# A change to a kernel

A Trainium2 kernel in raw Bass. Each change is traced through the code before it is run; then its result is given, and at the end why.

## The kernel

This version passes the check below. Parts that the changes do not touch are left out, as marked.

~~~python
from contextlib import ExitStack
import numpy as np
import concourse.bass as bass
from concourse import mybir
def program(nc, x, src, dst, edge_attr, pp_W1, pp_b1, pp_W2, pp_b2, pi_W1, pi_b1, pi_W2, pi_b2, pi_W3,
            ii_W1, ii_b1, ii_W2, ii_b2, out, u_tab, v_tab, loc_tab):
    f32, i32, u32, bf16 = mybir.dt.float32, mybir.dt.int32, mybir.dt.uint32, mybir.dt.bfloat16
    ALU, ACT, AX = mybir.AluOpType, mybir.ActivationFunctionType, mybir.AxisListType
    N, D = x.shape
    E, NB = edge_attr.shape
    P = 128
    EPS = 1e-5
    NPP = 50
    NP = N // NPP
    PAIRS = NPP // 2
    CHUNKS = [(q, min(4, PAIRS - q)) for q in range(0, PAIRS, 4)]
    NC = len(CHUNKS)
    HALF = 24
    X_CUTS = [0, 8, 24, 50]
    ON_ACT = (5, 6)
    SHARES = (slice(0, 112), slice(112, NP))
    TILES = 4
    GE = P * TILES
    FULL = E // GE
    PART = (E - FULL * GE) // TILES
    NG = FULL + 1
    RB = 4
    RQ = -(-NG // RB)
    W = P // 3
    BW = 512
    NBLK = -(-N // BW)
    F = NB * D
    FC = F // P
    NBT = TILES * NB
    QT = P // TILES
    UR = 8
    VR = 4
    HR = 4
    BR = 8
    BT = 4
    PIECE = 16
    PIECES = -(-FULL // PIECE)
    LD = 8
    UN = UR
    LOOP_END = NG // UN * UN
    VPR = 4
    assert NP * NPP == N and PART * TILES + FULL * GE == E and F == FC * P and NG <= PIECE * PIECES
    assert 3 * NB <= QT == 32 and UN % BR == 0 and 2 * D == P and RQ <= P
    ctx = ExitStack()
    with ctx:
        def sb(name, shape, dt=f32):
            return ctx.enter_context(nc.sbuf_tensor(name, shape, dt))
        def sem(name):
            return ctx.enter_context(nc.semaphore(name))
        def sems(name, n):
            return [sem(f"{name}{i}") for i in range(n)]
        x_sb = sb("x_sb", [NP, NPP * D])
        basis = sb("basis", [P, NG * NBT])
        src_e = sb("src_e", [P, NG * TILES], i32)
        loc_e = sb("loc_e", [P, NG * TILES])
        dst_e = loc_e[:, :].bitcast(i32)
        base_row = sb("base_row", [1, NG], i32)
        acc_all = sb("acc_all", [P, NBLK * BW])
        acc = acc_all[0:D + 1, :]
        ident = sb("ident", [P, P])
        ident_b = sb("ident_b", [P, P], bf16)
# ... lines 67 to 71 left out
        g_sb = sb("g_sb", [P, FC, D])
        w_out = sb("w_out", [D + 1, D])
        z_bias = sb("z_bias", [P, 1])
        s_bias = sb("s_bias", [P, 1])
# ... lines 76 to 81 left out
        st_sb = sb("st_sb", [P, 2, GE])
        b_parts = sb("b_parts", [P, 2 * PIECE, TILES, QT], bf16)
        b_rest = sb("b_rest", [P, PIECE, TILES, NB])
        bt_sb = sb("bt_sb", [P, BR, P], bf16)
        o_sb = sb("o_sb", [P, 2, FC, GE])
# ... lines 87 to 101 left out
        wt = sb("wt", [D, 3, D])
        a12 = sb("a12", [D, 2, D])
        w3t = sb("w3t", [D, F])
        b2col = sb("b2col", [D, 1])
        pb1col = sb("pb1col", [D, 1])
        b2row = sb("b2row", [1, D])
        uvw = sb("uvw", [P, 2, P])
        stats = sb("stats", [NP, 7, NPP])
        rowst = sb("rowst", [RQ, 5, RB])
        span1 = sb("span1", [1, 1])
        ones1 = sb("ones1", [1, P])
        zero1 = sb("zero1", [P, 1])
        dst_raw = sb("dst_raw", [RQ, RB, GE], i32)
        loc_rows = sb("loc_rows", [RQ, RB, TILES, P], bf16)
        a_t = acc_all[:, 0:PAIRS * NP]
        v_parts = acc_all[0:NP, PAIRS * NP:PAIRS * NP + VPR * 12 * D].bitcast(bf16).rearrange(
            "p (r i w d) -> p r i w d", r=VPR, w=3, d=D)
        h_t = st_sb[:, :, 0:4 * NP]
        u_out = basis[0:NP, 8 * PIECE * NBT:8 * PIECE * NBT + NPP * D].rearrange("p (i d) -> p i d", d=D)
        v_rest = loc_bc[0:NP].rearrange("p r e -> p (r e)").bitcast(f32).rearrange("p (r i d) -> p r i d", r=2, d=D)
        node_area = o_sb[0:NP, :, :, :].rearrange("p a c e -> p (a c e)")
        xn = node_area[:, 0:NPP * D].rearrange("p (i d) -> p i d", d=D)
        bn = node_area[:, NPP * D:NPP * (D + 6)].rearrange("p (i s) -> p i s", s=6)
        spread_ps = ctx.enter_context(nc.psum_tensor("spread_ps", [P, TILES, FC * P], f32))
        bank = [spread_ps[:, i, :] for i in range(TILES)] + [
            ctx.enter_context(nc.psum_tensor(f"bank{i}", [P, 512], f32))[:, :] for i in range(TILES, 8)]
        s_ps = [bank[4][:, 0:2 * P], bank[5][:, 0:2 * P]]
        z_ps, t_ps = bank[6][:, 0:2 * P], bank[6][:, 2 * P:2 * P + TILES * D]
        seg_ps = bank[7][0:D + 1, 0:W]
        blk_ps = bank[7][0:D + 1, :]
        x_in = sems("x_in", len(X_CUTS) - 1)
        w1_in = sem("w1_in")
        w2_in = sem("w2_in")
        weights_in = sem("weights_in")
        padded = sem("padded")
        consts = sem("consts")
        rows_in = sem("rows_in")
        first = sem("first")
        var_made = sem("var_made")
# ... lines 141 to 191 left out
        seg_ready = sem("seg_ready")
        acc_done = sem("acc_done")
        g_idx = sem("g_idx")
        g_rows = sem("g_rows")
# ... lines 196 to 201 left out
        g_z = sem("g_z")
        g_tt = sem("g_tt")
        g_tps = sem("g_tps")
        g_t = sem("g_t")
        g_hot = sem("g_hot")
        g_seg = sem("g_seg")
        acc_ready = sem("acc_ready")
        y_ps = sem("y_ps")
        y_ready = sem("y_ready")
        stored = sem("stored")
        block = ctx.enter_context(nc.Block())
        def nodes_of(c):
            q0, n = CHUNKS[c]
            return slice(2 * q0, 2 * (q0 + n)), 2 * n
        def ld_count(k):
            return 32 * (k // LD + 1)
        V_STORES = [32 * len(range(i, NC, VPR)) for i in range(VPR)]
        N_WEIGHTS = 8
        STEPS = range(NG + 5)
        def has(g):
            return 0 <= g < NG
        @block.sync
        def _(sp):
            xv = x.rearrange("(p i) d -> p (i d)", i=NPP)
            for k, (lo, hi) in enumerate(zip(X_CUTS, X_CUTS[1:])):
                for some in SHARES:
                    sp.dma_start(x_sb[some, lo * D:hi * D], xv[some, lo * D:hi * D]).then_inc(x_in[k], 16)
            edges = edge_attr[0:FULL * GE, :].rearrange("(g p j) b -> p g (j b)", p=P, j=TILES)
            bv = basis[:, :].rearrange("p (g f) -> p g f", f=NBT)
            ids = lambda of: of[0:FULL * GE].rearrange("(g p j) -> p g j", p=P, j=TILES)
            src_to = src_e[:, :].rearrange("p (g j) -> p g j", j=TILES)
            dst_to = dst_e.rearrange("p (g j) -> p g j", j=TILES)
            rest = lambda of: of[FULL * GE:E].rearrange("(p j) -> p j", j=TILES)
            def cut_of(k):
                return slice(k * PIECE, min((k + 1) * PIECE, FULL))
            def load_src(k):
                sp.dma_start(src_to[:, cut_of(k), :], ids(src)[:, cut_of(k), :]).then_inc(ld[k % LD], 16)
            def load_basis(k):
                sp.dma_start(bv[:, cut_of(k), :], edges[:, cut_of(k), :]).then_inc(ld[k % LD], 16)
            def load_last():
                sp.dma_start(src_e[0:PART, FULL * TILES:], rest(src)).then_inc(last_in, 16)
                sp.dma_start(basis[0:PART, FULL * NBT:], edge_attr[FULL * GE:E, :].rearrange(
                    "(p j) b -> p (j b)", j=TILES)).then_inc(last_in, 16)
# ... lines 245 to 263 left out
            load_basis(1)
            u_v = u_tab.rearrange("(p i) d -> p i d", i=NPP)
            v_v = v_tab.rearrange("(p i) w d -> p i (w d)", i=NPP)
            for c in range(NC):
                i, n = nodes_of(c)
                sp.wait_ge(u_ready, c + 1)
                for some in SHARES:
                    sp.dma_start(u_v[some, i, :], u_out[some, i, :]).then_inc(u_stored, 16)
            sp.wait_ge(loc_made, 1)
            sp.dma_start(loc_tab.rearrange("(b q) e -> q b e", b=RB),
                         loc_rows[:, :, :, :].rearrange("q b j p -> q b (j p)")).then_inc(loc_stored, 16)
            for c in range(NC):
                i, n = nodes_of(c)
                sp.wait_ge(v_ready, c + 1)
                for some in SHARES:
                    sp.dma_start(v_v[some, i, :], v_parts[some, c % VPR, 0:n, :, :].rearrange("p i w d -> p i (w d)")
                                 ).then_inc(v_stored[c % VPR], 16)
            sp.wait_ge(base_read, 1)
            sp.wait_ge(flag_ready, 1)
            is_fast = sp.value_load(fast[0:1, 0:1], min_val=0, max_val=1)
            for i in range(VPR):
                sp.wait_ge(v_stored[i], V_STORES[i])
            sp.wait_ge(loc_stored, 16)
            sp.wait_ge(u_stored, 32 * NC)
            with sp.If(is_fast):
                for n in range(NG):
                    if has(n):
                        g = n
                        k = g // PIECE + 2
                        if g % PIECE == 0 and k < PIECES:
                            if k >= LD:
                                sp.wait_ge(part1, k - LD + 1)
                            load_src(k)
                            load_basis(k)
                        if g == (PIECES - 2) * PIECE:
                            load_last()
                        start = sp.value_load(base_row[0:1, g:g + 1], min_val=0, max_val=N - W)
                        if g >= VR:
                            sp.wait_ge(hot_t_ready, g - VR + 1)
                        sp.dma_start(loc_bc[0:3 * W, g % VR, :], loc_tab[g:g + 1, :].to_broadcast(
                            [3 * W, GE])).then_inc(loc_in[g % VR], 16)
                        if g >= VR:
                            sp.wait_ge(s_ready, g - VR + 1)
                        sp.dma_start(v_win[:, g % VR, :], v_tab[bass.ds(start, W), :, :].rearrange("n w d -> w n d")
                                     ).then_inc(v_in[g % VR], 16)
            with sp.Else():
                for k in range(PIECES):
                    if k >= LD:
                        sp.wait_ge(ld[k % LD], ld_count(k - LD))
                    if k >= 2:
                        load_src(k)
                        load_basis(k)
                    sp.dma_start(dst_to[:, cut_of(k), :], ids(dst)[:, cut_of(k), :]).then_inc(cols_in, 16)
                load_last()
                sp.dma_start(dst_e[0:PART, FULL * TILES:], rest(dst)).then_inc(cols_in, 16)
            ov = out.rearrange("(p i) d -> p (i d)", i=NPP)
            cuts = [0, 3, 6, 7]
            for lo, hi in zip(cuts, cuts[1:]):
                cols = slice(lo * 8 * D, min(hi * 8, NPP) * D)
                sp.wait_ge(y_ready, hi)
                for some in SHARES:
                    sp.dma_start(ov[some, cols], x_sb[some, cols]).then_inc(stored, 16)
            sp.wait_ge(stored, 96)
        @block.gpsimd
        def _(pool):
            nc.gpsimd.memset(w1[:], 0.0)
            nc.gpsimd.memset(dst_raw[:, RB - 1, :], N)
            pool.drain().then_inc(padded, 1)
            nc.gpsimd.memset(ident[:], 0.0)
            pool.drain()
            nc.gpsimd.affine_select(out=ident[:], in_=ident[:], compare_op=ALU.not_equal, fill=1.0, base=0,
                                    pattern=[[-1, P]], channel_multiplier=1)
            nc.gpsimd.memset(ones1[:], 1.0)
            nc.gpsimd.memset(zero1[:], 0.0)
            nc.gpsimd.memset(uvw[:], 0.0)
            nc.gpsimd.iota(iota_i[:, 0:1], pattern=[[0, 1]], base=0, channel_multiplier=1)
            pool.drain().then_inc(consts, 1)
            nc.gpsimd.iota(iota_f[:], pattern=[[1, BW]], base=0, channel_multiplier=0,
                           allow_small_or_imprecise_dtypes=True)
            nc.gpsimd.memset(b_parts[:], 0.0)
            nc.gpsimd.memset(t_sb[:], 1.0)
            nc.gpsimd.memset(basis[:, FULL * NBT:], 0.0)
            nc.gpsimd.memset(src_e[:, FULL * TILES:], 0)
            nc.gpsimd.memset(dst_e[:, FULL * TILES:], N)
            pool.drain().then_inc(consts, 1)
            pool.wait_ge(flag_ready, 1)
            is_fast = pool.value_load(fast[0:1, 0:1], min_val=0, max_val=1)
            pool.wait_ge(u_stored, 32 * NC)
            with pool.If(is_fast):
                for g in range(NG):
                    k = g // PIECE
                    if g == FULL:
                        pool.wait_ge(last_in, 32)
                    if g % PIECE == 0:
                        pool.wait_ge(ld[k % LD], ld_count(k))
                    if g >= UR:
                        pool.wait_ge(s_ready, g - UR + 1)
                    for j in range(TILES):
                        pool.indirect_dma_start(
                            out=u_rows[:, g % UR, j, :], out_offset=None, in_=u_tab[:, :],
                            in_offset=bass.IndirectOffsetOnAxis(
                                ap=src_e[:, g * TILES + j:g * TILES + j + 1].bitcast(u32), axis=0),
                        ).then_inc(u_in[g % UR], 16)
            with pool.Else():
                for i in range(VPR):
                    pool.wait_ge(v_stored[i], V_STORES[i])
                v_lines = v_tab.rearrange("n w d -> n (w d)")
                with pool.Fori(0, NG) as g:
                    pool.wait_ge(g_idx, g + 1)
                    pool.sem_inc(held, 1)
                    for j in range(TILES):
                        pool.indirect_dma_start(
                            out=u_rows[:, 0, j, :], out_offset=None, in_=u_tab[:, :],
                            in_offset=bass.IndirectOffsetOnAxis(ap=idx_u[:, j:j + 1].bitcast(u32), axis=0),
                        ).then_inc(g_rows, 16)
                        pool.indirect_dma_start(
                            out=v_rows[:, j, :, :].rearrange("p w d -> p (w d)"), out_offset=None, in_=v_lines,
                            in_offset=bass.IndirectOffsetOnAxis(ap=idx_v[:, j:j + 1].bitcast(u32), axis=0),
                        ).then_inc(g_rows, 16)
        @block.scalar
        def _(act):
# ... lines 385 to 394 left out
            def root(h):
                i = (slice(0, HALF), slice(HALF, NPP))[h]
                act.wait_ge(var_made, h + 1)
                nc.scalar.activation(stats[:, 4, i], stats[:, 3, i], ACT.Sqrt).then_inc(sq_done, 1)
            def norm(c, h):
                act.wait_ge(scales, h + 1)
                i, n = nodes_of(c)
                for k in range(i.start, i.stop):
                    last = nc.scalar.activation(xn[:, k, :], x3[:, k, :], ACT.Identity, bias=stats[:, 6, k:k + 1],
                                                scale=stats[:, 5, k:k + 1])
                last.then_inc(normed_a, 1)
            def relu(c):
                n = CHUNKS[c][1] * NP
                act.wait_ge(ht_ps_ready, c + 1)
                if c >= 2:
                    act.wait_ge(a_ps_ready, c - 1)
                nc.scalar.activation(h_t[:, c % 2, 0:n], bank[c % 2][:, 0:n], ACT.Relu).then_inc(ht_ready, 1)
            def tanh(c):
                q0, n = CHUNKS[c]
                act.wait_ge(a_ps_ready, c + 1)
                nc.scalar.activation(a_t[:, q0 * NP:(q0 + n) * NP], bank[2 + c % 2][:, 0:n * NP], ACT.Tanh,
                                     bias=b1col[:, 0:1]).then_inc(a_ready, 1)
# ... lines 417 to 441 left out
            def v_one(c):
                n = 2 * CHUNKS[c][1]
                act.wait_ge(v_ps_ready, c + 1)
                if c >= VPR:
                    act.wait_ge(v_stored[c % VPR], 32 * (c // VPR))
                nc.scalar.copy(v_parts[:, c % VPR, 0:n, 0, :],
                               bank[c % 4][0:NP, 0:n * D].rearrange("p (i d) -> p i d", d=D)).then_inc(v_first, 1)
            def v_two(c):
                n = 2 * CHUNKS[c][1]
                act.wait_ge(v_rested, c + 1)
                nc.scalar.copy(v_parts[:, c % VPR, 0:n, 1, :], v_rest[:, c % 2, 0:n, :]).then_inc(v_second, 1)
            def places(b):
                return nc.scalar.activation(loc_rows[:, b, :, :].rearrange("q a (j e) -> q a j e", j=TILES),
                                            dst_raw[:, b, :].rearrange("q (a e j) -> q a j e", a=TILES, j=TILES),
                                            ACT.Identity, bias=rowst[:, 4, b:b + 1])
            act.wait_ge(rows_done, 1)
            for c in range(NC + 1):
# ... lines 459 to 464 left out
                if c == RB - 1:
                    act.drain().then_inc(loc_made, 1)
                if c == 1:
                    act.wait_ge(wprep_pe, 4)
# ... lines 469 to 474 left out
            for i in range(VPR):
                act.wait_ge(v_stored[i], V_STORES[i])
            nc.scalar.copy(acc, zero1[0:D + 1, 0:1].to_broadcast([D + 1, NBLK * BW])).then_inc(acc_zero, 1)
            act.wait_ge(flag_ready, 1)
            is_fast = act.value_load(fast[0:1, 0:1], min_val=0, max_val=1)
            def tanh_z(r):
                return nc.scalar.activation(tt_sb[:, r, :], z_ps, ACT.Tanh, bias=z_bias[:, 0:1])
            def copy_t(r):
                return nc.scalar.copy(t_sb[:, r, :, 0:D].rearrange("p (h q) c -> p q h c", h=2),
                                      t_ps.rearrange("p (q h c) -> p q h c", q=2, h=2))
            def copy_st(r):
                tiles = st_sb[:, r, :].rearrange("p (a q j e) -> p j q a e", a=TILES, q=2, j=2)
                for j in range(2):
                    part = slice(j * D, (j + 1) * D)
                    for h in range(2):
                        last = nc.scalar.activation(tiles[h * D:(h + 1) * D, j], s_ps[r][part].rearrange(
                            "p (q a e) -> p q a e", q=2, a=TILES), ACT.Identity, bias=s_bias[part, 0:1])
                return last
# ... lines 493 to 509 left out
            with act.Else():
                with act.Fori(0, NG) as g:
                    act.wait_ge(g_ps, g + 1)
                    copy_st(0)
                    act.drain().then_inc(g_st, 1)
                    act.wait_ge(g_z, g + 1)
                    tanh_z(0).then_inc(g_tt, 1)
# ... lines 517 to 519 left out
        def _(dve):
            x3 = x_sb[:, :].rearrange("p (i d) -> p i d", d=D)
            def bn_stats(i):
                for k in i:
                    last = nc.vector.bn_stats(bn[:, k, :], x3[:, k, :])
                return last
            def variance(h):
# ... lines 527 to 535 left out
                dve.drain()
                nc.vector.tensor_tensor(stats[:, 3, i], stats[:, 2, i], stats[:, 1, i], ALU.add).then_inc(var_made, 1)
                nc.vector.tensor_scalar(stats[:, 0, i], stats[:, 0, i], 0.5, None, ALU.mult)
            def scale(h):
                i = (slice(0, HALF), slice(HALF, NPP))[h]
                dve.wait_ge(sq_done, h + 1)
                nc.vector.reciprocal(stats[:, 5, i], stats[:, 4, i])
                dve.drain()
                nc.vector.scalar_tensor_tensor(out=stats[:, 6, i], in0=stats[:, 0, i], scalar=-1.0,
                                               in1=stats[:, 5, i], op0=ALU.mult, op1=ALU.mult).then_inc(scales, 1)
            def norm(c):
                i, n = nodes_of(c)
                wide = [NP, n, D]
                nc.vector.tensor_tensor(xn[:, i, :], x3[:, i, :], stats[:, 0, i].unsqueeze(2).to_broadcast(wide),
                                        ALU.subtract)
                dve.drain()
                nc.vector.tensor_tensor(xn[:, i, :], xn[:, i, :], stats[:, 5, i].unsqueeze(2).to_broadcast(wide),
                                        ALU.mult).then_inc(normed_v, 1)
            def u_copy(c):
                i, n = nodes_of(c)
                dve.wait_ge(u_ps_ready, c + 1)
                nc.vector.tensor_copy(u_out[:, i, :], bank[4 + c % 2][0:NP, 0:n * D].rearrange(
                    "p (i d) -> p i d", d=D)).then_inc(u_ready, 1)
# ... lines 559 to 586 left out
            dve.wait_ge(rows_in, 48)
            nc.vector.tensor_reduce(out=rowst[:, 0, :], in_=dst_raw[:], axis=AX.X, op=ALU.min)
            dve.drain()
            nc.vector.tensor_scalar(rowst[:, 2, :], rowst[:, 0, :], float(N - W), None, ALU.min)
            u_copy(1)
            dve.drain()
            nc.vector.tensor_reduce(out=rowst[:, 1, :], in_=dst_raw[:], axis=AX.X, op=ALU.max)
            nc.vector.tensor_scalar(rowst[:, 4, :], rowst[:, 2, :], -1.0, None, ALU.mult)
            u_copy(2)
            dve.drain()
            nc.vector.tensor_reduce(
                out=rowst[FULL - (RB - 1) * RQ:FULL - (RB - 1) * RQ + 1, 1, RB - 1:RB],
                in_=dst_raw[FULL - (RB - 1) * RQ:FULL - (RB - 1) * RQ + 1, RB - 1, 0:E - FULL * GE],
                axis=AX.X, op=ALU.max)
            dve.drain()
            nc.vector.tensor_tensor(rowst[:, 3, :], rowst[:, 1, :], rowst[:, 2, :], ALU.subtract
                                    ).then_inc(rows_done, 1)
            nc.vector.tensor_tensor(iota_p[:, 0:1], iota_p[:, 0:1], iota_p[:, 1:2], ALU.subtract)
            u_copy(3)
            dve.wait_ge(consts, 2)
            nc.vector.tensor_scalar(spread[:], iota_f[:, 0:NB].unsqueeze(2).to_broadcast([P, NB, D]),
                                    iota_8[:, 0:1], None, ALU.is_equal).then_inc(made, 1)
            u_copy(4)
            u_copy(5)
            u_copy(6)
            dve.wait_ge(starts_ps, 1)
            nc.vector.tensor_reduce(out=span1[:, 0:1], in_=bank[3][0:1, 0:NG], axis=AX.X, op=ALU.max)
            dve.drain()
            nc.vector.tensor_scalar(fast[:], span1[:, 0:1], float(W), None, ALU.is_lt).then_inc(flag_ready, 1)
            nc.vector.tensor_copy(base_row[:], bank[2][0:1, 0:NG]).then_inc(base_read, 1)
            dve.wait_ge(flag_ready, 1)
            is_fast = dve.value_load(fast[0:1, 0:1], min_val=0, max_val=1)
            def v_less(c):
                n = 2 * CHUNKS[c][1]
                dve.wait_ge(v_first, c + 1)
                if c >= 2:
                    dve.wait_ge(v_ready, c - 1)
                nc.vector.tensor_tensor(v_rest[:, c % 2, 0:n, :], bank[c % 4][0:NP, 0:n * D].rearrange(
                    "p (i d) -> p i d", d=D), v_parts[:, c % VPR, 0:n, 0, :], ALU.subtract).then_inc(v_rested, 1)
            def v_three(c):
                n = 2 * CHUNKS[c][1]
                dve.wait_ge(v_second, c + 1)
                nc.vector.tensor_tensor(v_parts[:, c % VPR, 0:n, 2, :], v_rest[:, c % 2, 0:n, :],
                                        v_parts[:, c % VPR, 0:n, 1, :], ALU.subtract).then_inc(v_ready, 1)
# ... lines 631 to 635 left out
            def products(r):
                return nc.vector.tensor_tensor(
                    o_sb[:, r, :, :].rearrange("p c (j e) -> p j c e", j=TILES),
                    st_sb[:, r, :].rearrange("p (j e) -> p j e", j=TILES).unsqueeze(2).to_broadcast(
                        [P, TILES, FC, P]),
                    spread_ps[:, :, :].rearrange("p j (c e) -> p j c e", c=FC), ALU.mult)
            def span_of(k):
                return min(PIECE, NG - k * PIECE)
            def parts_of(k):
                return b_parts[:, k % 2 * PIECE:k % 2 * PIECE + span_of(k), :, :]
            def rest_of(k):
                return b_rest[:, 0:span_of(k), :, :]
            def basis_of(k):
                return basis[:, k * PIECE * NBT:(k * PIECE + span_of(k)) * NBT].rearrange(
                    "p (g t b) -> p g t b", t=TILES, b=NB)
            def split_first(k):
                dve.wait_ge(ld[k % LD], ld_count(k))
                if k == PIECES - 1:
                    dve.wait_ge(last_in, 32)
                if k >= 2:
                    dve.wait_ge(turned, (k - 1) * (PIECE // BT))
                nc.vector.tensor_copy(parts_of(k)[:, :, :, 0:NB], basis_of(k)).then_inc(part1, 1)
            def split_less(k):
                dve.wait_ge(part1, k + 1)
                nc.vector.tensor_tensor(rest_of(k), basis_of(k), parts_of(k)[:, :, :, 0:NB], ALU.subtract
                                        ).then_inc(part1r, 1)
            def split_second(k):
                dve.wait_ge(part1r, k + 1)
                nc.vector.tensor_copy(parts_of(k)[:, :, :, NB:2 * NB], rest_of(k)).then_inc(part2, 1)
            def split_third(k):
                dve.wait_ge(part2, k + 1)
                nc.vector.tensor_tensor(parts_of(k)[:, :, :, 2 * NB:3 * NB], rest_of(k),
                                        parts_of(k)[:, :, :, NB:2 * NB], ALU.subtract).then_inc(part3, 1)
            def turn(m):
                g = m * BT
                dve.wait_ge(part3, g // PIECE + 1)
                if g >= BR:
                    dve.wait_ge(spread_ready, g - BR + BT)
                nc.vector.transpose(
                    bt_sb[:, g % BR:g % BR + BT, :].rearrange("p g e -> p (g e)"),
                    b_parts[:, g % (2 * PIECE):g % (2 * PIECE) + BT, :, :].rearrange("p g t q -> p (g t q)")
                ).then_inc(turned, 1)
            def places():
                dve.wait_ge(loc_ps, 1)
                for a in range(TILES):
                    last = nc.vector.tensor_copy(loc_e[:, :].rearrange("p (g a) -> p a g", a=TILES)[:, a],
                                                 bank[4 + a][:, 0:NG])
                last.then_inc(loc_ready, 1)
            def pick_t(g):
                dve.wait_ge(loc_in[g % VR], 16 * (g // VR + 1))
                if g >= 2:
                    dve.wait_ge(s_ready, g - 1)
                nc.vector.tensor_scalar(hot_t[:, g % 2, :], loc_bc[0:3 * W, g % VR, :], iota_p[0:3 * W, 0:1], None,
                                        ALU.is_equal).then_inc(hot_t_ready, 1)
            with dve.If(is_fast):
                split_first(0)
                split_less(0)
                split_second(0)
                split_third(0)
                turn(0)
                places()
                pick_t(0)
                for n in STEPS:
                    if n == 4:
                        dve.wait_ge(acc_zero, 1)
                    if has(n - 4):
                        g = n - 4
                        start = dve.value_load(base_row[0:1, g:g + 1], min_val=0, max_val=N - W)
                        window = acc_all[0:D + 1, bass.ds(start, W)]
                        if g >= 1:
                            dve.wait_ge(acc_done, g)
                        dve.wait_ge(seg_ready, g + 1)
                        nc.vector.tensor_tensor(window, window, seg_ps, ALU.add).then_inc(acc_done, 1)
                    k = n // PIECE + 1
                    if k < PIECES:
                        if n % PIECE == 6:
                            split_first(k)
                        if n % PIECE == 8:
                            split_less(k)
                        if n % PIECE == 10:
                            split_second(k)
                        if n % PIECE == 12:
                            split_third(k)
                    if n % BT == 2 and has(n + 2):
                        turn((n + 2) // BT)
                    if has(n + 1):
# ... lines 722 to 732 left out
                            ALU.is_equal).then_inc(hot_ready, 1)
                    if has(n - 1):
                        g = n - 1
                        dve.wait_ge(st_ready, g + 1)
                        if g >= 2:
                            dve.wait_ge(z_ready, g - 1)
                        dve.wait_ge(spread_ready, g + 1)
                        products(g % 2).then_inc(o_ready, 1)
                dve.wait_ge(acc_done, NG)
            with dve.Else():
                for k in range(PIECES - LD, PIECES):
                    dve.wait_ge(ld[k % LD], ld_count(k))
                dve.wait_ge(last_in, 32)
                dve.wait_ge(cols_in, 16 * (PIECES + 1))
                dve.wait_ge(acc_zero, 1)
                dve.sem_inc(g_seg, 1)
                with dve.Fori(0, NG) as g:
                    nc.vector.tensor_copy(idx_u[:], src_e[:, bass.ds(g * TILES, TILES)])
                    nc.vector.tensor_copy(dcur[:], dst_e[:, bass.ds(g * TILES, TILES)])
# ... lines 752 to 758 left out
                    nc.vector.tensor_copy(parts[:, :, 0:NB], values)
                    dve.drain()
                    nc.vector.tensor_scalar(idx_v[:], dcur[:], float(N - 1), None, ALU.min).then_inc(g_idx, 1)
                    nc.vector.tensor_tensor(left, values, parts[:, :, 0:NB], ALU.subtract)
                    dve.drain()
                    nc.vector.tensor_copy(parts[:, :, NB:2 * NB], left)
                    dve.drain()
                    nc.vector.tensor_tensor(parts[:, :, 2 * NB:3 * NB], left, parts[:, :, NB:2 * NB], ALU.subtract)
                    dve.drain()
                    nc.vector.transpose(bt_sb[:, 0, :], parts.rearrange("p t q -> p (t q)")).then_inc(g_turned, 1)
                    dve.wait_ge(g_rows, (g + 1) * (2 * TILES * 16))
                    nc.vector.tensor_tensor(s_sb[:], u_rows[:, 0], v_rows[:, :, 0, :], ALU.add)
                    for w in (2, 1):
                        dve.drain()
                        last = nc.vector.tensor_tensor(s_sb[:], s_sb[:], v_rows[:, :, w, :], ALU.add)
                    last.then_inc(g_s, 1)
                    dve.wait_ge(g_st, g + 1)
# ... lines 776 to 778 left out
                    with dve.Fori(0, NBLK) as blk:
                        dve.wait_ge(g_seg, g * NBLK + blk + 1)
                        for j in range(TILES):
                            last = nc.vector.tensor_scalar(hot_blk[:, j, :], iota_f[:], dhot[:, j:j + 1], None,
                                                           ALU.is_equal)
                        last.then_inc(g_hot, 1)
                        dve.drain()
                        nc.vector.tensor_scalar(dhot[:], dhot[:], -float(BW), None, ALU.add)
                        dve.wait_ge(g_seg, g * NBLK + blk + 2)
                        block_sums = acc_all[0:D + 1, bass.ds(blk * BW, BW)]
                        nc.vector.tensor_tensor(block_sums, block_sums, blk_ps, ALU.add)
                        dve.drain()
            dve.drain().then_inc(acc_ready, 1)
            for c in range(7):
                n = min(8, NPP - 8 * c) * D
                dve.wait_ge(y_ps, c + 1)
                nc.vector.tensor_tensor(x_sb[:, c * 512:c * 512 + n], x_sb[:, c * 512:c * 512 + n],
                                        bank[c][0:NP, 0:n], ALU.add).then_inc(y_ready, 1)
        @block.tensor
        def _(pe):
            TWICE = (slice(0, D), slice(D, P))
            def transposes(c):
                q0, n = CHUNKS[c]
                if c in ON_ACT:
                    pe.wait_ge(normed_a, ON_ACT.index(c) + 1)
                else:
                    pe.wait_ge(normed_v, len([k for k in range(c) if k not in ON_ACT]) + 1)
                if c >= 2:
                    pe.wait_ge(ht_ready, c - 1)
                for q in range(n):
                    last = nc.tensor.transpose(
                        bank[c % 2][:, q * NP:(q + 1) * NP],
                        xn[:, 2 * (q0 + q):2 * (q0 + q) + 2, :].rearrange("p i d -> p (i d)"), ident[0:NP, 0:NP])
                last.then_inc(ht_ps_ready, 1)
            def layer1(c):
                n = CHUNKS[c][1] * NP
                pe.wait_ge(ht_ready, c + 1)
                if c >= 2:
                    pe.wait_ge(a_ready, c - 1)
                if c == 0:
                    pe.wait_ge(w1_in, 48)
                nc.tensor.matmul(bank[2 + c % 2][:, 0:n], w1[:], h_t[:, c % 2, 0:n], start=True,
                                 stop=True).then_inc(a_ps_ready, 1)
            def layer2(c, side, to):
                q0, n = CHUNKS[c]
                for q in range(n):
                    last = nc.tensor.matmul(
                        to[0:NP, q * 2 * D:(q + 1) * 2 * D].rearrange("p (i d) -> p i d", d=D),
                        a_t[:, (q0 + q) * NP:(q0 + q + 1) * NP], uvw[:, :, side * D:(side + 1) * D],
                        start=True, stop=True)
                return last
            def u_rows_of(c):
                pe.wait_ge(a_ready, c + 1)
                if c == 0:
                    pe.wait_ge(wprep_act, 3)
                if c >= 2:
                    pe.wait_ge(u_ready, c - 1)
                layer2(c, 0, bank[4 + c % 2]).then_inc(u_ps_ready, 1)
            def v_rows_of(c):
                if c >= 4:
                    pe.wait_ge(v_rested, c - 3)
                layer2(c, 1, bank[c % 4]).then_inc(v_ps_ready, 1)
# ... lines 841 to 911 left out
            is_fast = pe.value_load(fast[0:1, 0:1], min_val=0, max_val=1)
            def has_group(n, u, lag, first, last_pass):
                if first:
                    return u >= lag
                return not last_pass or n + u - lag < NG
            def sum_v(u):
                for q in range(2):
                    for j in range(2):
                        tile = 2 * q + j
                        nc.tensor.matmul(
                            s_ps[u % 2][TWICE[j], q * P:(q + 1) * P].rearrange("k (a e) -> k a e", a=TILES),
                            v_win[:, u % VR, :],
                            hot_t[:, u % 2, :].rearrange("w (a t e) -> w t a e", a=TILES, t=TILES)[:, tile],
                            start=(q == 0), stop=False)
            def place_rows(rows, r, alone):
                for q in range(2):
                    last = nc.tensor.matmul(s_ps[r][:, q * P:(q + 1) * P],
                                            rows[:, 2 * q:2 * q + 2, :].rearrange("p j k -> p (j k)"), ident[:],
                                            start=alone and q == 0, stop=(q == 1))
                return last
            def spread_basis(r):
                for c in range(FC):
                    for a in range(TILES):
                        q = slice(QT * a, QT * a + 3 * NB)
                        last = nc.tensor.matmul(spread_ps[:, a, c * P:(c + 1) * P],
                                                spread[q, 2 * c:2 * c + 2, :].rearrange("p b k -> p (b k)"),
                                                bt_sb[q, r, :], start=True, stop=True)
                return last
            def z_group(r):
                for c in range(FC):
                    for h in range(2):
                        last = nc.tensor.matmul(z_ps[h * D:(h + 1) * D, 0:2 * P], g_sb[:, c, :],
                                                o_sb[:, r, c, 2 * h * P:(2 * h + 2) * P],
                                                start=(c == 0), stop=(c == FC - 1))
                return last
            def t_transposes(r):
                for q in range(2):
                    last = nc.tensor.transpose(t_ps[:, q * P:(q + 1) * P], tt_sb[:, r, q * P:(q + 1) * P], ident[:])
                return last
            def step(n, u, first, last_pass):
                def of(lag):
                    return has_group(n, u, lag, first, last_pass)
                def seen(lag, more=0):
                    return n + (u - lag + 1 + more)
                if of(0):
                    pe.wait_ge(v_in[u % VR], n * (16 // VR) + 16 * (u // VR + 1))
                    pe.wait_ge(hot_t_ready, seen(0))
                    if of(2):
                        pe.wait_ge(st_ready, seen(2))
                    sum_v(u)
                    pe.wait_ge(u_in[u], n * (64 // UR) + 64)
                    place_rows(u_rows[:, u, :, :], u % 2, False).then_inc(s_ready, 1)
                if of(1):
                    if (u - 1) % BT == 0:
                        pe.wait_ge(turned, (n >> 2) + ((u - 1) // BT + 1))
                    if of(2):
                        pe.wait_ge(o_ready, seen(2))
                    spread_basis((u - 1) % BR).then_inc(spread_ready, 1)
                if of(2):
                    pe.wait_ge(o_ready, seen(2))
                    if of(3):
                        pe.wait_ge(t_ready, seen(3))
                    z_group(u % 2).then_inc(z_ready, 1)
                if of(3):
                    pe.wait_ge(t_ready, seen(3))
                    pe.wait_ge(hot_ready, seen(3))
                    if of(4):
                        pe.wait_ge(acc_done, seen(4))
                    for j in range(TILES):
                        last = nc.tensor.matmul(seg_ps, t_sb[:, (u - 3) % 2, j, :], hot[:, (u - 3) % HR, j, :],
                                                start=(j == 0), stop=(j == TILES - 1))
                    last.then_inc(seg_ready, 1)
                if of(2):
                    pe.wait_ge(tt_ready, seen(2))
                    t_transposes(u % 2).then_inc(t_ps_ready, 1)
            with pe.If(is_fast):
                pe.wait_ge(loc_ready, 1)
                for u in range(UN):
                    step(0, u, True, False)
                with pe.Fori(UN, LOOP_END, UN) as n:
                    for u in range(UN):
                        step(n, u, False, False)
                for n in range(LOOP_END, NG + 5, UN):
                    for u in range(UN):
                        step(n, u, False, True)
            with pe.Else():
                with pe.Fori(0, NG) as g:
                    pe.wait_ge(g_s, g + 1)
                    place_rows(s_sb, 0, True).then_inc(g_ps, 1)
                    pe.wait_ge(g_turned, g + 1)
                    spread_basis(0).then_inc(g_spread, 1)
# ... lines 1003 to 1005 left out
                    t_transposes(0).then_inc(g_tps, 1)
                    pe.wait_ge(g_t, g + 1)
                    pe.sem_inc(held, 1)
                    with pe.Fori(0, NBLK) as blk:
                        pe.wait_ge(g_hot, g * NBLK + blk + 1)
                        for j in range(TILES):
                            last = nc.tensor.matmul(blk_ps, t_sb[:, 0, j, :], hot_blk[:, j, :],
                                                    start=(j == 0), stop=(j == TILES - 1))
                        last.then_inc(g_seg, 1)
            pe.wait_ge(acc_ready, 1)
            nodes = acc[:, 0:N].rearrange("c (p i) -> c i p", i=NPP)
            for c in range(7):
                for i in range(8 * c, min(8 * c + 8, NPP)):
                    for part in (slice(0, D), slice(D, NP)):
                        last = nc.tensor.matmul(bank[c][part, (i - 8 * c) * D:(i - 8 * c + 1) * D],
                                                nodes[:, i, part], w_out[:], start=True, stop=True)
                last.then_inc(y_ps, 1)
NAMES = ["x", "src", "dst", "edge_attr_8"] + ["L0_gnn_" + n for n in (
    "pp_W1", "pp_b1", "pp_W2", "pp_b2", "pi_W1", "pi_b1", "pi_W2", "pi_b2", "pi_W3", "ii_W1", "ii_b1", "ii_W2",
    "ii_b2")]
def kernel(**inputs):
    import concourse.bacc as bacc
    from concourse.bass_utils import run_bass_kernel_spmd
    nc = bacc.Bacc("TRN2", target_bir_lowering=False, num_devices=1)
    arrays = {n: np.ascontiguousarray(inputs[n]) for n in NAMES}
    aps = [nc.dram_tensor(n, arrays[n].shape, mybir.dt.from_np(arrays[n].dtype), kind="ExternalInput").ap()
# ... lines 1032 to 1034 left out
    out = nc.dram_tensor("out", (n_nodes, d), f32, kind="ExternalOutput").ap()
    u_tab = nc.dram_tensor("u_tab", (n_nodes, d), f32).ap()
    v_tab = nc.dram_tensor("v_tab", (n_nodes, 3, d), mybir.dt.bfloat16).ap()
    loc_tab = nc.dram_tensor("loc_tab", (392, 512), mybir.dt.bfloat16).ap()
    program(nc, *aps, out, u_tab, v_tab, loc_tab)
    r = run_bass_kernel_spmd(nc, [arrays], core_ids=[0])
    return r.results[0]["out"]
~~~

## The check

Each version is built for the chip and then run in the instruction-level simulator with its race detector on. The run must end, and the outputs must be finite and agree with the reference within bounds. A version can fail by a data race, a semaphore race, a deadlock, NaN or inf, wrong values, a read of memory that it has not written, or a refusal by the build. The simulator fills memory that was never written with NaN and refuses most reads of bytes that still belong to an earlier tile. The race detector takes semaphore waits and drains, with what follows from them, as order. Queue order serves between TensorE's matmuls and transposes, except in the row-tile case below; on another engine it does not order a compute instruction's write after an earlier compute instruction's read, whatever the distance. It also counts as data races, when nothing orders them, two engines on one PSUM bank and 32-partition quadrant, reads included; two matmuls from different row tiles of one tiling mode into one bank and quadrant; and two Pool instructions in which different Q7 cores both read or both write the same 16 partitions, the cores being counted from each operand's start partition. A wait on an engine's compute instruction covers its earlier compute instructions. Most reads of SBUF or PSUM bytes last written under another tensor's name are refused, padding included.

## Change 1, to the kernel above

~~~diff
--- before.py
+++ after.py
@@ -42,8 +42,15 @@
     PIECES = -(-FULL // PIECE)
     LD = 8
     UN = UR
-    LOOP_END = NG // UN * UN
+    EARLY = N // 5 * 4
+    EPP, LPP = EARLY // NP, (N - EARLY) // NP
+    SLICE = 7
+    BATCHES = -(-EPP // SLICE)
+    LATE_G = NG - 33
+    Y_STEP = LATE_G + 6
+    LOOP_END = Y_STEP // UN * UN
     VPR = 4
+    assert EPP * NP == EARLY and LPP * NP == N - EARLY and LPP == 10 and Y_STEP + 4 * BATCHES < NG + 4
     assert NP * NPP == N and PART * TILES + FULL * GE == E and F == FC * P and NG <= PIECE * PIECES
     assert 3 * NB <= QT == 32 and UN % BR == 0 and 2 * D == P and RQ <= P
     ctx = ExitStack()
@@ -108,7 +115,7 @@
         uvw = sb("uvw", [P, 2, P])
         stats = sb("stats", [NP, 7, NPP])
         rowst = sb("rowst", [RQ, 5, RB])
-        span1 = sb("span1", [1, 1])
+        span1 = sb("span1", [1, 2])
         ones1 = sb("ones1", [1, P])
         zero1 = sb("zero1", [P, 1])
         dst_raw = sb("dst_raw", [RQ, RB, GE], i32)
@@ -128,6 +135,7 @@
         s_ps = [bank[4][:, 0:2 * P], bank[5][:, 0:2 * P]]
         z_ps, t_ps = bank[6][:, 0:2 * P], bank[6][:, 2 * P:2 * P + TILES * D]
         seg_ps = bank[7][0:D + 1, 0:W]
+        y_area = bank[7][0:NP, D:D + SLICE * D]
         blk_ps = bank[7][0:D + 1, :]
         x_in = sems("x_in", len(X_CUTS) - 1)
         w1_in = sem("w1_in")
@@ -208,6 +216,7 @@
         acc_ready = sem("acc_ready")
         y_ps = sem("y_ps")
         y_ready = sem("y_ready")
+        x_again = sem("x_again")
         stored = sem("stored")
         block = ctx.enter_context(nc.Block())
         def nodes_of(c):
@@ -218,6 +227,8 @@
         V_STORES = [32 * len(range(i, NC, VPR)) for i in range(VPR)]
         N_WEIGHTS = 8
         STEPS = range(NG + 5)
+        def slices_of(b):
+            return range(SLICE * b, min(SLICE * b + SLICE, EPP))
         def has(g):
             return 0 <= g < NG
         @block.sync
@@ -285,6 +296,18 @@
                 sp.wait_ge(v_stored[i], V_STORES[i])
             sp.wait_ge(loc_stored, 16)
             sp.wait_ge(u_stored, 32 * NC)
+            def load_x():
+                sides = [(0, EPP, x[0:EARLY, :]), (EPP, NPP, x[EARLY:N, :])]
+                for lo, hi, of in sides:
+                    for some in SHARES:
+                        sp.dma_start(x_sb[some, lo * D:hi * D], of.rearrange("(p i) d -> p (i d)", i=hi - lo)[some, :]
+                                     ).then_inc(x_again, 16)
+            oe = out[0:EARLY, :].rearrange("(p i) d -> p (i d)", i=EPP)
+            ol = out[EARLY:N, :].rearrange("(p i) d -> p (i d)", i=LPP)
+            def store_early(lo, hi):
+                cols = slice(lo * D, hi * D)
+                for some in SHARES:
+                    sp.dma_start(oe[some, cols], x_sb[some, cols]).then_inc(stored, 16)
             with sp.If(is_fast):
                 for n in range(NG):
                     if has(n):
@@ -297,6 +320,11 @@
                             load_basis(k)
                         if g == (PIECES - 2) * PIECE:
                             load_last()
+                        if g == PIECE // 2:
+                            load_x()
+                        if g == NG - 6:
+                            sp.wait_ge(y_ready, 4)
+                            store_early(0, 4 * SLICE)
                         start = sp.value_load(base_row[0:1, g:g + 1], min_val=0, max_val=N - W)
                         if g >= VR:
                             sp.wait_ge(hot_t_ready, g - VR + 1)
@@ -316,14 +344,17 @@
                     sp.dma_start(dst_to[:, cut_of(k), :], ids(dst)[:, cut_of(k), :]).then_inc(cols_in, 16)
                 load_last()
                 sp.dma_start(dst_e[0:PART, FULL * TILES:], rest(dst)).then_inc(cols_in, 16)
-            ov = out.rearrange("(p i) d -> p (i d)", i=NPP)
-            cuts = [0, 3, 6, 7]
-            for lo, hi in zip(cuts, cuts[1:]):
-                cols = slice(lo * 8 * D, min(hi * 8, NPP) * D)
-                sp.wait_ge(y_ready, hi)
+                load_x()
+                sp.wait_ge(y_ready, 4)
+                store_early(0, 4 * SLICE)
+            sp.wait_ge(y_ready, BATCHES)
+            store_early(4 * SLICE, EPP)
+            for b in range(2):
+                cols = slice(b * LPP // 2 * D, (b + 1) * LPP // 2 * D)
+                sp.wait_ge(y_ready, BATCHES + b + 1)
                 for some in SHARES:
-                    sp.dma_start(ov[some, cols], x_sb[some, cols]).then_inc(stored, 16)
-            sp.wait_ge(stored, 96)
+                    sp.dma_start(ol[some, cols], x_sb[some, EPP * D:][:, cols]).then_inc(stored, 16)
+            sp.wait_ge(stored, 128)
         @block.gpsimd
         def _(pool):
             nc.gpsimd.memset(w1[:], 0.0)
@@ -611,6 +642,11 @@
             u_copy(6)
             dve.wait_ge(starts_ps, 1)
             nc.vector.tensor_reduce(out=span1[:, 0:1], in_=bank[3][0:1, 0:NG], axis=AX.X, op=ALU.max)
+            nc.vector.tensor_reduce(out=span1[:, 1:2], in_=bank[2][0:1, LATE_G:NG], axis=AX.X, op=ALU.min)
+            dve.drain()
+            nc.vector.tensor_scalar(span1[:, 1:2], span1[:, 1:2], float(EARLY), float(W), ALU.is_lt, ALU.mult)
+            dve.drain()
+            nc.vector.tensor_tensor(span1[:, 0:1], span1[:, 0:1], span1[:, 1:2], ALU.max)
             dve.drain()
             nc.vector.tensor_scalar(fast[:], span1[:, 0:1], float(W), None, ALU.is_lt).then_inc(flag_ready, 1)
             nc.vector.tensor_copy(base_row[:], bank[2][0:1, 0:NG]).then_inc(base_read, 1)
@@ -687,6 +723,11 @@
                     dve.wait_ge(s_ready, g - 1)
                 nc.vector.tensor_scalar(hot_t[:, g % 2, :], loc_bc[0:3 * W, g % VR, :], iota_p[0:3 * W, 0:1], None,
                                         ALU.is_equal).then_inc(hot_t_ready, 1)
+            def add_early(b):
+                cols = slice(slices_of(b).start * D, slices_of(b).stop * D)
+                dve.wait_ge(y_ps, b + 1)
+                nc.vector.tensor_tensor(x_sb[:, cols], x_sb[:, cols], y_area[:, 0:len(slices_of(b)) * D], ALU.add
+                                        ).then_inc(y_ready, 1)
             with dve.If(is_fast):
                 split_first(0)
                 split_less(0)
@@ -700,12 +741,17 @@
                         dve.wait_ge(acc_zero, 1)
                     if has(n - 4):
                         g = n - 4
-                        start = dve.value_load(base_row[0:1, g:g + 1], min_val=0, max_val=N - W)
+                        start = dve.value_load(base_row[0:1, g:g + 1], min_val=EARLY if g >= LATE_G else 0,
+                                               max_val=N - W)
                         window = acc_all[0:D + 1, bass.ds(start, W)]
                         if g >= 1:
                             dve.wait_ge(acc_done, g)
                         dve.wait_ge(seg_ready, g + 1)
                         nc.vector.tensor_tensor(window, window, seg_ps, ALU.add).then_inc(acc_done, 1)
+                    b = (n - Y_STEP) // 4 - 1
+                    if n >= Y_STEP + 4 and n % 4 == Y_STEP % 4 and b < BATCHES:
+                        dve.wait_ge(x_again, 64)
+                        add_early(b)
                     k = n // PIECE + 1
                     if k < PIECES:
                         if n % PIECE == 6:
@@ -739,6 +785,7 @@
                         dve.wait_ge(spread_ready, g + 1)
                         products(g % 2).then_inc(o_ready, 1)
                 dve.wait_ge(acc_done, NG)
+                dve.drain().then_inc(acc_ready, 1)
             with dve.Else():
                 for k in range(PIECES - LD, PIECES):
                     dve.wait_ge(ld[k % LD], ld_count(k))
@@ -788,12 +835,15 @@
                         block_sums = acc_all[0:D + 1, bass.ds(blk * BW, BW)]
                         nc.vector.tensor_tensor(block_sums, block_sums, blk_ps, ALU.add)
                         dve.drain()
-            dve.drain().then_inc(acc_ready, 1)
-            for c in range(7):
-                n = min(8, NPP - 8 * c) * D
-                dve.wait_ge(y_ps, c + 1)
-                nc.vector.tensor_tensor(x_sb[:, c * 512:c * 512 + n], x_sb[:, c * 512:c * 512 + n],
-                                        bank[c][0:NP, 0:n], ALU.add).then_inc(y_ready, 1)
+                dve.drain().then_inc(acc_ready, 1)
+                dve.wait_ge(x_again, 64)
+                for b in range(BATCHES):
+                    add_early(b)
+            for b in range(2):
+                cols = slice((EPP + b * LPP // 2) * D, (EPP + (b + 1) * LPP // 2) * D)
+                dve.wait_ge(y_ps, BATCHES + b + 1)
+                nc.vector.tensor_tensor(x_sb[:, cols], x_sb[:, cols], bank[b][0:NP, 0:LPP // 2 * D], ALU.add
+                                        ).then_inc(y_ready, 1)
         @block.tensor
         def _(pe):
             TWICE = (slice(0, D), slice(D, P))
@@ -948,6 +998,20 @@
                 for q in range(2):
                     last = nc.tensor.transpose(t_ps[:, q * P:(q + 1) * P], tt_sb[:, r, q * P:(q + 1) * P], ident[:])
                 return last
+            early = acc[:, 0:EARLY].rearrange("c (p i) -> c i p", i=EPP)
+            late = acc[:, EARLY:N].rearrange("c (p i) -> c i p", i=LPP)
+            def y_slice(to, sums):
+                for part in (slice(0, D), slice(D, NP)):
+                    last = nc.tensor.matmul(to[part, :], sums[:, part], w_out[:], start=True, stop=True)
+                return last
+            def y_early(b, r):
+                i = slices_of(b)
+                if r == 0 and b >= 1:
+                    pe.wait_ge(y_ready, b)
+                for k in i[2 * r:2 * r + 2]:
+                    last = y_slice(y_area[:, (k - i.start) * D:(k - i.start + 1) * D], early[:, k, :])
+                    if k == i.stop - 1:
+                        last.then_inc(y_ps, 1)
             def step(n, u, first, last_pass):
                 def of(lag):
                     return has_group(n, u, lag, first, last_pass)
@@ -984,6 +1048,10 @@
                 if of(2):
                     pe.wait_ge(tt_ready, seen(2))
                     t_transposes(u % 2).then_inc(t_ps_ready, 1)
+                if last_pass and Y_STEP <= n + u < Y_STEP + 4 * BATCHES:
+                    if n + u == Y_STEP:
+                        pe.wait_ge(acc_done, LATE_G)
+                    y_early((n + u - Y_STEP) // 4, (n + u - Y_STEP) % 4)
             with pe.If(is_fast):
                 pe.wait_ge(loc_ready, 1)
                 for u in range(UN):
@@ -1012,13 +1080,14 @@
                             last = nc.tensor.matmul(blk_ps, t_sb[:, 0, j, :], hot_blk[:, j, :],
                                                     start=(j == 0), stop=(j == TILES - 1))
                         last.then_inc(g_seg, 1)
+                pe.wait_ge(acc_ready, 1)
+                for b in range(BATCHES):
+                    for r in range(4):
+                        y_early(b, r)
             pe.wait_ge(acc_ready, 1)
-            nodes = acc[:, 0:N].rearrange("c (p i) -> c i p", i=NPP)
-            for c in range(7):
-                for i in range(8 * c, min(8 * c + 8, NPP)):
-                    for part in (slice(0, D), slice(D, NP)):
-                        last = nc.tensor.matmul(bank[c][part, (i - 8 * c) * D:(i - 8 * c + 1) * D],
-                                                nodes[:, i, part], w_out[:], start=True, stop=True)
+            for b in range(2):
+                for i in range(LPP // 2):
+                    last = y_slice(bank[b][0:NP, i * D:(i + 1) * D], late[:, b * LPP // 2 + i, :])
                 last.then_inc(y_ps, 1)
 NAMES = ["x", "src", "dst", "edge_attr_8"] + ["L0_gnn_" + n for n in (
     "pp_W1", "pp_b1", "pp_W2", "pp_b2", "pi_W1", "pi_b1", "pi_W2", "pi_b2", "pi_W3", "ii_W1", "ii_b1", "ii_W2",
~~~

### Trace

1. Hunks in order.
   - Constants: `EARLY`, `EPP`, `LPP`, `SLICE`, `BATCHES`, `LATE_G`, `Y_STEP`; `LOOP_END` shrinks.
   - `span1` gains a column.
   - `y_area` is a view of `bank[7]`, columns D to D+7D.
   - A new semaphore `x_again` and a helper `slices_of`.
   - SP: `load_x` rewrites `x_sb` in a split row layout, `store_early` and late stores write `out`, and `stored` ends at 128.
   - DVE: a late-base test folded into `fast`, `add_early`, `min_val=EARLY` on late windows, `acc_ready` moved into both branches, and a two-batch tail.
   - PE: `y_slice`, `y_early` at the end of late steps, an early pass in the slow branch, and a tail on banks 0 and 1.

2. Numbers. D = 64 from `2 * D == P`, NB = 8 and FC = 4. `loc_tab` has 392 = RB*RQ rows, so RQ = 98 and NG lies in 389..392. The sizes that fit are N = 6250, NP = 125, E = 200000, hence FULL = 390, PART = 80, NG = 391 (the exact input sizes are not printed). Then EARLY = 5000, EPP = 40, LPP = 10, BATCHES = 6, LATE_G = 358, Y_STEP = 364 and LOOP_END = 360. The assert asks 364+24 = 388 < 395, which holds. The device loop runs 8..352, and the Python tail runs n = 360, 368, 376, 384, 392. Steps 360 to 395 use `not last_pass or n + u - lag < NG`, so coverage is complete.

3. Do the fast flag and the late base test work? `bank[2][0:1, 358:391]` is read after `starts_ps`, just as the existing `base_row` copy reads that row. The minimum becomes 42 if below 5000, else 0. It is max'ed into the span, and `is_lt` 42 then gives 0 for a bad case. Each step has a drain before it. `span1[:, 1:2]` is written before it is read. This closes.

4. May `load_x` overwrite `x_sb` while normalisation still reads it? SP reaches it after `u_stored` reaches 32*NC and after the `v_stored` waits. Those rest on every U chunk, hence on every `normed_v`/`normed_a` transpose. The later reader, `add_early`, waits `x_again` at 64, and four DMAs of 16 give 64. Row mapping: early columns come from `x[0:5000]` with i=40, late ones from `x[5000:]` with i=10. The stores use the same split, so values land on their rows. Stored count: two for the first early store, two for the second, four late, 8*16 = 128. It matches.

5. Are the early sums final when PE reads them? At step 364 PE waits `acc_done >= 358`, so groups 0..357 are added. Later windows load with `min_val=EARLY`, a bound that the late base test of step 3 makes true: their columns start at 5000 or above, while `early` covers 0..4999. The operands are disjoint.

6. Batches by hand. b=0 takes slices 0..6: r=0 gives 0,1; r=1 2,3; r=2 4,5; r=3 gives 6 and increments `y_ps`, at step 367. DVE runs `add_early(0)` at n=368. PE step 368 (b=1, r=0) waits `y_ready >= 1`. Before that, PE step 368 has issued the seg matmuls of g=365 and `spread_ready` for g=367, and everything DVE step 368 needs after `add_early` lies in earlier PE work. `add_early(0)` itself needs only `y_ps` and `x_again`. No cycle. b=5 has slices 35..39: r=2 gives 39 and increments at step 386, and DVE takes it at n=388. SP at g=385 waits `y_ready >= 4`, reached at DVE step 380, while group 385 is first needed at `pick_t` in step 384. This is not a deadlock.

7. Which accesses share bank 7? `seg_ps = bank[7][0:65, 0:42]` and `y_area = bank[7][0:125, 64:512]`. The columns are disjoint, but the partitions overlap in quadrants 0, 1 and 2. The Trainium skill's PSUM page says a different address in the same bank and quadrant still collides, and that two different engines there raise `PSUM_COLLISION`. Accumulation is safe: the four seg matmuls are consecutive and every y matmul is a closed group, so cleared bits harm no open sum. The open question is DVE against PE.

8. Step 364 on PE. It waits `acc_done` for group 360 (`seen(4)` = 361), writes `seg_ps` for g=361 and increments `seg_ready` to 362. Then come `pe.wait_ge(tt_ready, seen(2))`, the transposes into bank 6, `pe.wait_ge(acc_done, LATE_G)` (358, already met) and the y matmuls into bank 7. On DVE, the read of `seg_ps` for g=361 happens at n=365: `dve.wait_ge(seg_ready, g + 1)` with 362, then `tensor_tensor(window, window, seg_ps, ...)`. What puts that read before the y matmuls? `acc_done >= 362` would, and PE waits for that at step 365, after them.

9. Could `tt_ready` carry the order? `tt_ready` 363 is the tanh of g=362, fed by `z_ready`, then by `o_ready` of g=362, which DVE makes at n=363. The read in question sits at DVE n=365, later in program order, so this visible chain does not cover it. The ACT fast-branch lines are left out, so no claim is made about further waits there. What the printed names give is tanh behind z and `copy_t` behind the transposes, neither of which needs `acc_done`. Could the read instead be after the y matmuls? It is released by `seg_ready`, attached to the earlier seg matmul, so it is free to overlap them. No order stands either way.

10. The wait `y_ready >= b` at r=0 does not help: `add_early(b-1)` at DVE step s follows the window add of g=s-4, but PE step s has just released g=s-3. The steps r=1, 2, 3 have no such wait at all.

11. The reverse pair. At DVE n=368, the window add of g=364 increments `acc_done` to 365, and `add_early(0)` then reads `y_area`. PE step 368 waits `acc_done` for 365 and writes `seg_ps` for g=365 in bank 7. The `y_ready` wait is only at the end of that step, so this read of bank 7 is also unordered with a PE write to it. It is a second instance of the same fault.

12. Remaining places. In the slow branch `acc_ready` precedes the early batches, and `y_ready` guards each reuse of `y_area` there, so it is ordered. The tail banks 0 and 1 follow `acc_ready`, incremented by a DVE drain after all `products` reads. Output partitions 0:64 and 64:125 start on column tiles, and M = 61 is legal. Each SBUF name is written before its new read.

13. Weighing. Values, counts and progress hold in the printed code. The fault met first is at step 364: the y matmuls write bank 7 while the window add of g=361 may read its quadrants 0 to 2, with no semaphore between them. It recurs at most of the following y steps. The forecast is a data race, through a PSUM bank conflict. The one thing that could overturn it is an unseen ACT wait on `acc_done`.

Verdict before the run: it fails with a data race (chance of passing: 6 in 100).

### Result

The version failed with a data race.

~~~text
PsumBankConflict: PSUM bank conflict (core 0): DVE READ(bank7) and the earlier PE WRITE(bank7) both use PSUM bank 7, partitions 0-31, and nothing orders them: the earlier instruction is PE instruction #13228 and engine DVE is only synchronized with PE instructions through #13223.
Prior Instruction I-28860 :  PE Matmult out=[dt.float32@bank7_set+128:[[512, 64], [1, 64]]] in=[dt.float32@w_out_set:[[64, 65], [1, 64]], dt.float32@acc_all_set+1:[[6656, 65], [40, 64]]] start_tensor_calc=True stop_tensor_calc=True tile_size=(128, 64) tile_position=(0, 0) 
Current Instruction I-26714 : DVE TensorTensor out=[dt.float32@acc_all_set:R[DVE_tmp_26717][[6656, 65], [1, 42]]] in=[dt.float32@acc_all_set:R[DVE_tmp_26717][[6656, 65], [1, 42]], dt.float32@bank7_set:[[512, 65], [1, 42]]] op=AluOpType.add  update:S[acc_done]++1
~~~

## Trying a fix

Step 8 found it: PE #13228 is a y matmul into `bank7` at +128, and the DVE window add reads bank 7 synchronized only through #13223. Every y step needs that add first. Step 11's reverse pair needs `y_ready` before `seg_ps` is rewritten, step 388 included.

~~~diff
--- before.py
+++ after.py
@@ -1042,4 +1042,6 @@
                     if of(4):
                         pe.wait_ge(acc_done, seen(4))
+                    if last_pass and n + u in range(Y_STEP + 4, Y_STEP + 4 * BATCHES + 1, 4):
+                        pe.wait_ge(y_ready, (n + u - Y_STEP) // 4)
                     for j in range(TILES):
                         last = nc.tensor.matmul(seg_ps, t_sb[:, (u - 3) % 2, j, :], hot[:, (u - 3) % HR, j, :],
@@ -1050,6 +1052,5 @@
                     t_transposes(u % 2).then_inc(t_ps_ready, 1)
                 if last_pass and Y_STEP <= n + u < Y_STEP + 4 * BATCHES:
-                    if n + u == Y_STEP:
-                        pe.wait_ge(acc_done, LATE_G)
+                    pe.wait_ge(acc_done, seen(3))
                     y_early((n + u - Y_STEP) // 4, (n + u - Y_STEP) % 4)
             with pe.If(is_fast):
~~~

At step s, `seen(3)` is s-2, so group s-3 is added before the y matmuls; the next window add waits a later `seg_ready`. At 364 the count is 362, above 358. Steps 368 to 388 wait `y_ready` 1 to 6 before `seg_ps`. DVE needs only earlier PE work for both waits, so no printed cycle forms. Left-out ACT and hot lines, or a hidden second fault, remain the risk. Chance of passing: 86 in 100.

The patched version passed the check.

The pass bears out the `seg_ps` fault and shows that both waits let the run end. Neither hunk was tested alone, so step 11's pair is not proven by a run, and the patched version was not run on a chip. The patch cures the fault. PE gives up the overlap of its y matmuls with the latest window add. Step 387 waits too, though `y_early(5, 3)` issues no matmul. Calling `y_early` right after `pe.wait_ge(acc_done, seen(4))`, before the seg matmuls, is another place; step 388, which makes no `y_early` call, would still need its `y_ready` wait.

## Why change 1 failed

The rule that decides the case is one PSUM bank and 32-partition quadrant for two engines, whatever the columns. It comes from the stated check and the Trainium skill's PSUM page, which gives `PSUM_COLLISION` and mostly wrong reads when such accesses overlap, so a chip can be harmed (not run). Before the change, bank 7's fast-path writes waited on `acc_done`, and the output matmuls on `acc_ready`.

The trace in hindsight. The forecast was right by the right cause. Step 8 decided it: `acc_done >= 362` covers the read of g=361 at DVE n=365, and PE awaited it only at step 365. The failing run settles the doubt of steps 9 and 13: no left-out ACT wait orders this pair. Step 3 leaned partly on unprinted PE lines that fill `bank[2]`. Step 11's second race holds in the code, but no run showed it by itself. The patched version waits for it at every fourth step from 368 to 388. Step 388 has no y matmul, but its seg matmuls would otherwise meet `add_early(5)`.

To carry over. When new matmuls write a PSUM bank and quadrant that another engine still reads, whatever the columns, check that each is issued after a wait that covers every read already released, and that the next read waits, directly or through another engine that has waited, for a semaphore increment on the new matmul, on a later matmul or transpose, or on a drain behind it. Check the reverse pair too, the new reader against the old writer.
